# Interleaved row-to-tile mapping for the edge path, with the block and batch plan, table and output DMAs and their semaphore counts, and one scratch alias adapted to it

A Trainium2 kernel in raw Bass, reviewed for correctness before it was run.

## The reference

~~~python
import numpy as np
import jax
import jax.numpy as jnp
def _softmax(x, axis=-1):
    return jax.nn.softmax(x, axis=axis)
def _gelu(x):
    return jax.nn.gelu(x, approximate=True)
def _silu(x):
    return jax.nn.silu(x)
def _sigmoid(x):
    return jax.nn.sigmoid(x)
def _layernorm(x, axis=-1, eps=1e-05):
    m = jnp.mean(x, axis=axis, keepdims=True)
    v = jnp.var(x, axis=axis, keepdims=True)
    return (x - m) / jnp.sqrt(v + eps)
def _scatter_add(tgt, idx, src, axis=0):
    return tgt.at[idx].add(src)
def _segment_sum(src, seg, n):
    return jax.ops.segment_sum(src, seg, n)
kernel_name = 'mk_adj_preln_d2_adj_r2_5b7474'
def setup_inputs(seed: int=0):
    np.random.seed(seed)
    _w = jnp.asarray
    def _rec_inputs():
        import jax
        import jax.numpy as jnp
        _gk = jax.random.key(seed)
        x = -0.000929 + 1 * jax.random.normal(jax.random.fold_in(_gk, 1), (4096, 128), jnp.float32)
        _w = (1.0 + jnp.arange(4096, dtype=jnp.float32)) ** (-0.5)
        _w = _w / _w.mean()
        _pij = jnp.clip(0.000976562 * _w[:, None] * _w[None, :], 0.0, 1.0)
        _a = jax.random.uniform(jax.random.fold_in(_gk, 2), (4096, 4096)) < _pij
        adj = _a.astype(jnp.int32)
        return (x, adj)
    x, adj = _rec_inputs()
    def _L0_gnn_setup():
        import jax, jax.numpy as jnp
        import numpy as np
        NEG_INF = -9000000000000000.0
        ALPHA = 0.2
        key = jax.random.key(seed)
        k1, k2, k3, k4 = jax.random.split(key, 4)
        N, F_IN, H, D = (4096, 128, 4, 32)
        h = jax.random.normal(k1, (N, F_IN), dtype=jnp.float32)
        adj = jax.random.randint(k2, (N, N), 0, 2, dtype=jnp.int32)
        W = jax.random.normal(k3, (F_IN, H * D), dtype=jnp.float32) * (1.0 / np.sqrt(F_IN))
        a = jax.random.normal(k4, (1, H, 2 * D), dtype=jnp.float32)
        return {'h': h, 'adj': adj, 'W': W, 'a': a}
    _L0_gnn_all = _L0_gnn_setup()
    _L0_gnn_in = {k: v for k, v in _L0_gnn_all.items() if k in ('W', 'a')}
    del _L0_gnn_all
    def _L1_gnn_setup():
        import jax, jax.numpy as jnp
        import numpy as np
        from jax import lax
        N = 4096
        D = 128
        CHUNK = 128
        key = jax.random.key(seed)
        k1, k2 = jax.random.split(key)
        x = jax.random.normal(k1, (N, D), dtype=jnp.float32)
        adj = jax.random.randint(k2, (N, N), 0, 2, dtype=jnp.int32)
        return {'x': x, 'adj': adj}
    _L1_gnn_all = _L1_gnn_setup()
    _L1_gnn_in = {k: v for k, v in _L1_gnn_all.items() if k in ()}
    del _L1_gnn_all
    return {'x': x, 'adj': adj, 'L0_gnn_W': _L0_gnn_in['W'], 'L0_gnn_a': _L0_gnn_in['a']}
def reference(x, adj, L0_gnn_W, L0_gnn_a):
    import jax
    import jax.numpy as jnp
    def _L0_gnn_ref(h, adj, W, a):
        import jax, jax.numpy as jnp
        import numpy as np
        NEG_INF = -9000000000000000.0
        ALPHA = 0.2
        N = h.shape[0]
        H = a.shape[1]
        D = a.shape[2] // 2
        Wh = (h @ W).reshape(N, H, D)
        a_src = a[0, :, :D]
        a_dst = a[0, :, D:]
        s_src = jnp.einsum('nhd,hd->nh', Wh, a_src)
        s_dst = jnp.einsum('nhd,hd->nh', Wh, a_dst)
        e = s_src[:, None, :] + s_dst[None, :, :]
        e = jnp.where(e >= 0, e, ALPHA * e)
        e = jnp.where(adj[:, :, None] > 0, e, NEG_INF)
        attention = jax.nn.softmax(e, axis=1)
        h_prime = jnp.einsum('ijh,jhd->ihd', attention, Wh)
        return jax.nn.elu(h_prime.reshape(N, H * D))
    def _L1_gnn_ref(x, adj):
        import jax, jax.numpy as jnp
        import numpy as np
        from jax import lax
        N = 4096
        D = 128
        CHUNK = 128
        n, d = x.shape
        neg = jnp.finfo(x.dtype).min
        adj_chunks = adj.reshape(n // CHUNK, CHUNK, n)
        def step(carry, a):
            mask = a != 0
            masked = jnp.where(mask[:, :, None], x[None, :, :], neg)
            m = jnp.max(masked, axis=1)
            has_nbr = jnp.any(mask, axis=1)
            out = jnp.where(has_nbr[:, None], m, jnp.zeros((), x.dtype))
            return (carry, out)
        _, out = lax.scan(step, None, adj_chunks)
        return out.reshape(n, d)
    h = jnp.maximum(_layernorm(x, axis=-1), 0.0)
    x = x + _L0_gnn_ref(h, adj, L0_gnn_W, L0_gnn_a)
    h = jnp.maximum(_layernorm(x, axis=-1), 0.0)
    x = x + _L1_gnn_ref(h, adj)
    return x
_drawn_inputs = setup_inputs
def setup_inputs(seed=0):
    import zlib
    import numpy as np
    out = dict(_drawn_inputs(seed))
    spreads = {}
    factors = {}
    for name, (base, spread) in spreads.items():
        noise = np.random.default_rng([zlib.crc32(name.encode()), seed]).standard_normal(out[name].shape)
        drawn = base * np.exp(spread * noise) if base else spread * noise
        out[name] = jnp.asarray(drawn.astype(out[name].dtype))
    for name, factor in factors.items():
        out[name] = (out[name] * factor).astype(out[name].dtype)
    return out
~~~

## The kernel before

This version passed the check below.

Parts that the change does not touch are left out, as marked.

~~~python
from contextlib import ExitStack
import concourse.bass as bass
from concourse import mybir
F32 = mybir.dt.float32
I32 = mybir.dt.int32
I16 = mybir.dt.int16
BF16 = mybir.dt.bfloat16
F16 = mybir.dt.float16
ALU = mybir.AluOpType
ACT = mybir.ActivationFunctionType
AX = mybir.AxisListType.X
P = 128
ALPHA = 0.2
NEG_INF = -9000000000000000.0
EPS = 1e-05
class Chain:
    def __init__(self, eng, sem, base=0):
        self.eng, self.sem, self.base, self.n = eng, sem, base, 0
    def step(self, ins):
        self.n += 1
        ins.then_inc(self.sem, 1)
        self.eng.wait_ge(self.sem, self.base + self.n)
def general_path(nc, x, adj, W, a, out):
    N, D = x.shape
    H = a.shape[1]
    HD = a.shape[2] // 2
    T = N // P
    TG = 4
    NGRP = T // TG
    WX = D + 2 * H
    x_v = x.rearrange("(t p) d -> p t d", p=P)
    out_v = out.rearrange("(t p) d -> p t d", p=P)
    with ExitStack() as top:
        def sb(name, shape, dt=F32):
            return top.enter_context(nc.sbuf_tensor(name, shape, dt))
        ps = top.enter_context(nc.psum_tensor("ps", [P, 8, 512], F32))
# ... lines 37 to 57 left out
        def layernorm(tag, load_x):
            with ExitStack() as ctx:
                def sem(name):
                    return ctx.enter_context(nc.semaphore(f"{tag}_{name}"))
# ... lines 62 to 67 left out
                @block.sync
                def _(sp):
                    if load_x:
                        sp.dma_start(wx[:, 0:D], W).then_inc(w_in, 16)
                        sp.dma_start(abc[:, :], a.rearrange("o h k -> o (h k)").broadcast_to([P, 2 * D])).then_inc(w_in, 16)
                        sp.dma_start(xs[:, :, :], x_v).then_inc(x_in, 16)
                @block.gpsimd
                def _(pool):
                    if load_x:
                        nc.gpsimd.memset(ident[:, :], 0.0).then_inc(id0, 1)
                        pool.wait_ge(id0, 1)
                        nc.gpsimd.affine_select(out=ident[:, :], in_=ident[:, :], compare_op=ALU.not_equal, fill=1.0,
                                                base=0, pattern=[[-1, P]], channel_multiplier=1).then_inc(id1, 1)
                G = 8
                NC_ = T // G
                @block.vector
                def _(dve):
                    ch = Chain(dve, chain)
                    if load_x:
                        dve.wait_ge(w_in, 32)
                        for k in range(2):
                            ch.step(nc.vector.tensor_tensor(
                                wa[:, :, k, :], abc[:, :].rearrange("p (h s d) -> p h s d", h=H, s=2)[:, :, k, :],
                                wx[:, 0:D].rearrange("p (h d) -> p h d", h=H), ALU.mult))
                        nc.vector.tensor_reduce(wx[:, D:D + H], wa[:, :, 1, :], AX, ALU.add).then_inc(wx_ready, 1)
                        nc.vector.tensor_reduce(wx[:, D + H:D + 2 * H], wa[:, :, 0, :], AX, ALU.add).then_inc(wx_ready, 1)
                        dve.wait_ge(wx_ready, 2)
                        nc.vector.tensor_copy(wab[:, :, :], wx[:, D:D + H].rearrange("p (h o) -> p h o", o=1).broadcast_to([P, H, P])).then_inc(wx_ready, 1)
                        dve.wait_ge(x_in, 16)
                    for c in range(NC_):
                        g = slice(c * G, c * G + G)
# ... lines 99 to 113 left out
                def _(act):
# ... lines 115 to 121 left out
                    for g in range(NGRP):
                        act.wait_ge(tr_done, g + 1)
                        nc.scalar.copy(hT[:, g * 512:(g + 1) * 512], ps[:, g % 2, :]).then_inc(hT_ready, 1)
                        if load_x:
                            act.wait_ge(mm_done, g + 1)
                            nc.scalar.copy(whx[:, g * TG:g * TG + TG, :].rearrange("p (b k) w -> p b (k w)", b=2),
                                           ps[:, 2 + 2 * (g % 2):4 + 2 * (g % 2), 0:2 * WX]).then_inc(whx_ready, 1)
                    if load_x:
                        for h in range(H):
# ... lines 131 to 161 left out
        def dense_attention():
            with ExitStack() as ctx:
                def sem(name):
                    return ctx.enter_context(nc.semaphore(f"g0_{name}"))
# ... lines 166 to 169 left out
                C = T // 4
                STEPS = 2 + H * 6 + 4
                @block.sync
                def _(sp):
                    with sp.Fori(0, T) as t:
                        sp.wait_ge(tile_done, t + 1)
                        sp.dma_start(adjt[:, :], adj[bass.ds(t * P, P), :]).then_inc(adj_in, 16)
                @block.vector
                def _(dve):
                    nc.vector.memset(hp[:, :], 0.0).then_inc(tile_done, 1)
                    dve.wait_ge(tile_done, 1)
                    with dve.Fori(0, T) as t:
                        ch = Chain(dve, chain, t * STEPS)
                        ch.step(nc.vector.tensor_scalar(scur[:, :], whx[:, bass.ds(t, 1), D + H:D + 2 * H].rearrange("p o h -> p (o h)"), 1.0, None, ALU.mult))
                        dve.wait_ge(adj_in, t * 16 + 16)
                        ch.step(nc.vector.tensor_scalar(negm[:, :], adjt[:, :], -NEG_INF, NEG_INF, ALU.mult, ALU.add))
                        for h in range(H):
# ... lines 187 to 196 left out
                        xt = xs[:, bass.ds(t, 1), :].rearrange("p o d -> p (o d)")
                        nc.vector.tensor_scalar(u[:, 0:D], hp[:, :], 0.0, None, ALU.min).then_inc(elu_in, 1)
                        dve.wait_ge(elu_out, t + 1)
                        ch.step(nc.vector.scalar_tensor_tensor(out=u[:, 0:D], in0=hp[:, :], scalar=0.0, in1=u[:, D:2 * D], op0=ALU.max, op1=ALU.add))
# ... lines 201 to 242 left out
        def dense_max():
            with ExitStack() as ctx:
                def sem(name):
                    return ctx.enter_context(nc.semaphore(f"g1_{name}"))
                NB = 4
# ... lines 248 to 251 left out
                @block.sync
                def _(sp):
                    with sp.Fori(0, N // NB) as i:
                        for b in range(NB):
                            sp.wait_ge(copied, i * NB + NB)
                            sp.dma_start(tb[:, b, :].bitcast(I32), adj[bass.ds(i * NB + b, 1), :].broadcast_to([P, N])).then_inc(mask_in[b], 16)
                    sp.wait_ge(summed, T)
                    sp.dma_start(out_v, hn[:, :, :]).then_inc(out_done, 16)
                    sp.wait_ge(out_done, 16)
                @block.vector
                def _(dve):
# ... lines 263 to 273 left out
                    for t in range(T):
                        dve.wait_ge(tr_done, t + 1)
                        nc.vector.tensor_tensor(hn[:, t, :], ps[:, t % 4, 0:D], xs[:, t, :], ALU.add).then_inc(summed, 1)
                @block.tensor
                def _(pe):
                    pe.wait_ge(copied, N + NB)
                    for t in range(T):
                        if t >= 4:
                            pe.wait_ge(summed, t - 3)
                        nc.tensor.transpose(ps[:, t % 4, 0:P], outT[:, t * P:(t + 1) * P], ident[:, :]).then_inc(tr_done, 1)
        layernorm("ln0", True)
        dense_attention()
        layernorm("ln1", False)
        dense_max()
def edge_batches(tiles):
    blocks = {1: 11, 2: 8, 3: 7, 4: 6, 5: 6}
    def unit(t):
        b = blocks.get(t, 5 if t < 10 else 4 if t < 18 else 3)
        return (t, 0, 1, 24 if t < 4 else 16, 8 if t < 4 else 4 if t < 11 else 2, b)
    hubs = [(0, r, 8, 32, 4, 3) for r in range(8)]
    cuts = [1, 2, 4, 7, 11, 16, 22, 28, tiles]
    return [hubs[0:4], hubs[4:8]] + [[unit(t) for t in range(a, b)] for a, b in zip(cuts, cuts[1:])]
def flat(unit):
    return unit[2] == 1 and unit[3] == 8 * unit[4]
BITS = 8
BIG = 1e30
WORD = 2.0 ** -25
class Plan:
    def __init__(self, tiles):
        self.batches = edge_batches(tiles)
        self.units = [u for b in self.batches for u in b]
        self.n, self.nb = len(self.units), len(self.batches)
        self.unit0, self.size, self.at, self.block0, self.free_after = [], [], [], [], []
        self.off = []
        self.unit_block0 = []
        n = un = 0
        for k, batch in enumerate(self.batches):
            size = sum(u[5] for u in batch)
            self.unit0.append(un)
            un += len(batch)
            self.size.append(size)
            self.block0.append(n)
            offs = [sum(u[5] for u in batch[:j]) for j in range(len(batch))]
            self.off.append(offs)
            self.unit_block0 += [n + o for o in offs]
            n += size
        users = [[0, 1]] + [[k] for k in range(2, self.nb)]
        room = [max(sum(self.size[k] for k in u) for u in users[s::3]) for s in range(3)]
        for i, user in enumerate(users):
            at = sum(room[:i % 3])
            for k in user:
                self.at.append(at)
                at += self.size[k]
                self.free_after.append(users[i - 3][-1] if i >= 3 else -1)
        self.ring = sum(room)
        self.word_at, self.word_room = [], 0
        for k, batch in enumerate(self.batches):
            at = 0 if k == self.nb - 1 else self.word_room
            for u in batch:
                self.word_at.append(at)
                at += 8 * u[4]
            self.word_room = max(self.word_room, at)
        self.blocks = n
        self.last = [max(i for i in range(self.n) if self.units[i][0] == t) for t in range(tiles)]
        self.batch_of_unit = [k for k, b in enumerate(self.batches) for _ in b]
    def steps(self, k):
        u = self.batches[min(k, self.nb - 1)][0]
        return u[4] - 1 if flat(u) else 0
    def wide(self, k):
        return self.batches[min(k, self.nb - 1)][0][3] + 7 + self.steps(k)
    def whole(self, k):
        return [] if k == 0 or not 0 <= k < self.nb else [0, 1] if k == 1 else [k]
    def tiles(self, k):
        return sorted({u[0] for j in self.whole(k) for u in self.batches[j]})
def edge_path(nc, x, adj, W, a, out, top, missed):
    N, D = x.shape
    H = a.shape[1]
    HD = a.shape[2] // 2
    T = N // P
    WX = D + 2 * H
    C = N // BITS
    plan = Plan(T)
    RING = plan.ring
    NV, NB, NBT = plan.n, plan.blocks, plan.nb
    MAXB = max(g[5] for g in plan.units)
    NA = 6
    NN = 2
    wh_table = nc.dram_tensor("wh_table", [N, WX], F32).ap()
    h1_table = nc.dram_tensor("h1_table", [N, D], F32).ap()
    x_v = x.rearrange("(t p) d -> p t d", p=P)
    wh_v = wh_table.rearrange("(t p) d -> p t d", p=P)
    h1_v = h1_table.rearrange("(t p) d -> p t d", p=P)
    out_v = out.rearrange("(t p) d -> p t d", p=P)
    def sb(name, shape, dt=F32):
        return top.enter_context(nc.sbuf_tensor(name, shape, dt))
    ps = top.enter_context(nc.psum_tensor("psf", [P, 8, 512], F32))
    ident = sb("identf", [P, P])
    identb = sb("identb", [P, P], BF16)
    iota = sb("iota", [P, P], I16)
    xs = sb("xsf", [P, T, D])
    idx = sb("idx", [P, NB], I32)
    meta = sb("meta", [P, NB, 3])
    kq = sb("kq", [P, NB])
    last_q = sb("last_q", [P, NB])
    keep = sb("keep", [P, NB])
    def edge_attention():
      with ExitStack() as ctx:
        def sbl(name, shape, dt=F32):
            return ctx.enter_context(nc.sbuf_tensor(name, shape, dt))
        def sem(name):
            return ctx.enter_context(nc.semaphore(name))
        U = max(len(b) for b in plan.batches)
        XW = max(len(b) * plan.wide(k) for k, b in enumerate(plan.batches))
        SK = max(sum(u[5] for u in b) * b[0][3] for b in plan.batches)
        UK = max(len(b) * b[0][3] for b in plan.batches)
        SIZE = max(plan.size)
        adjt = sbl("adjf", [P, NA, N // 2], I32)
        Rm = sbl("Rm", [P, RING, P], BF16)
        OQ = sbl("OQ", [P, RING, P])
        G = sbl("G", [P, RING, WX])
# ... lines 394 to 397 left out
        whsum = G[:, 40:44, 0:D]
        hTb = OQ[:, 0:8, :]
        whx = OQ[:, 24:24 + -(-T * WX // P), :].rearrange("p a b -> p (a b)")[:, 0:T * WX].rearrange("p (t w) -> p t w", w=WX)
        tri = sbl("tri", [P, P])
# ... lines 402 to 408 left out
        X = sbl("X", [P, 2, XW])
# ... lines 410 to 428 left out
        prod = E2[:, 0:SK]
        wsel = sbl("wsel", [P, max(len(b) * b[0][3] for b in plan.batches if 8 * b[0][4] > b[0][3])])
        mv = sbl("mv", [P, 8, H])
        mrow = sbl("mrow", [P, U, H])
# ... lines 433 to 439 left out
        den = sbl("den", [P, U, H])
        hp = sbl("hp_f", [P, U, D])
        ex = sbl("ex", [P, U, D])
        dnone = sbl("dnone", [P, U, P])
        h1b = sbl("h1b", [P, U, D])
        mwh = sbl("mwh", [P, D + H])
        stats = sbl("stats", [P, 8, 6])
        agg = sbl("agg", [P, T, 2])
        veps = sbl("veps", [P, T])
        rstd = sbl("rstd", [P, T])
        half = sbl("half", [P, T])
        bias = sbl("bias", [P, T])
        wx = OQ[:, 60:62, :].rearrange("p a b -> p (a b)")[:, 0:WX]
        abc = OQ[:, 8:10, :].rearrange("p a b -> p (a b)")
        wa = OQ[:, 10:12, :].rearrange("p a b -> p (a b)").rearrange("p (h s d) -> p h s d", h=H, s=2)
        w_in, x_in = sem("w_in"), [sem(f"x_in{c}") for c in range(4)]
        adj_in = [sem(f"adj_in{b}") for b in range(NA)]
        packed, words_used, words_summed = sem("packed"), sem("words_used"), sem("words_summed")
        consts, pchain, chain = sem("consts"), sem("pchain"), sem("chain")
        packw_ready, wx_ready = sem("packw_ready"), sem("wx_ready")
        var0_ready, rstd0_ready, c0_ready = sem("var0_ready"), sem("rstd0_ready"), sem("c0_ready")
        tr0_done, hT_ready, mm0_done, whx_ready = sem("tr0_done"), sem("hT_ready"), sem("mm0_done"), sem("whx_ready")
        wh_stored, ident_ready, summed, c0_pool = sem("wh_stored"), sem("ident_ready"), sem("summed"), sem("c0_pool")
        mean_done, mean_ready, s_copied = sem("mean_done"), sem("mean_ready"), sem("s_copied")
        x_ready, off_done, r_ready, xb_ready = sem("x_ready"), sem("off_done"), sem("r_ready"), sem("xb_ready")
# ... lines 465 to 469 left out
        d_ready, p_ready, g_ready, agg_done = sem("d_ready"), sem("p_ready"), sem("g_ready"), sem("agg_done")
        ag_ready = sem("ag_ready")
        hp_ready, ex_ready, var1_ready, rstd1_ready = sem("hp_ready"), sem("ex_ready"), sem("var1_ready"), sem("rstd1_ready")
        h1_ready, h1_stored = sem("h1_ready"), sem("h1_stored")
        block = ctx.enter_context(nc.Block("edges0"))
        oq_n = [0]
        for k in range(NBT):
            oq_n.append(oq_n[-1] + -(-plan.size[k] // 8))
        gat_need, tot = [], [0, 0]
        for k in range(NBT):
            tot[k % 2] += 16 * plan.size[k]
            gat_need.append(tot[k % 2])
        POINTS = 4
        POOL_LN = T // 8 - 1
        NCONST = 1 + BITS + 8 + 1
        TAKE = [3, 4, 4, 4, 4, 4, 4, 4]
        TAKE += [T - 1 - sum(TAKE)]
        def taken(k, j):
            if k < 0:
                return plan.last[0] + 1
            part = TAKE[k] * (j + 1) // POINTS if k < len(TAKE) and (k or j >= 2) else 0
            tiles = sum(TAKE[:k]) + part
            return plan.last[min(tiles, T - 1)] + 1
        def words_done(k, j):
            return max([t for t in range(T) if plan.last[t] < taken(k, j)], default=-1)
        def words_free(k, j):
            return min(words_done(k, j) + 2, T - 1)
        assert all(taken(k, POINTS - 2) >= plan.unit0[k + 1] + len(plan.batches[k + 1]) for k in range(NBT - 1))
        @block.sync
        def _(sp):
            sp.dma_start(wx[:, 0:D], W).then_inc(w_in, 16)
            sp.dma_start(abc[:, :], a.rearrange("o h k -> o (h k)").broadcast_to([P, 2 * D])).then_inc(w_in, 16)
            def load_adj(m):
                if m >= NA:
                    sp.wait_ge(packed, (m - NA) // 2 + 1)
                t, c = m // 2, (m % 2) * (N // 2)
                sp.dma_start(adjt[:, m % NA, :], adj[t * P:(t + 1) * P, c:c + N // 2]).then_inc(adj_in[m % NA], 16)
            for c in range(4):
                g = slice(c * T // 4, (c + 1) * T // 4)
                sp.dma_start(xs[:, g, :], x_v[:, g, :]).then_inc(x_in[c], 16)
                if c in (1, 2):
                    load_adj(c - 1)
            for m in range(2, 2 * T):
                load_adj(m)
        @block.gpsimd
        def _(pool):
            ch = Chain(pool, pchain)
            ch.step(nc.gpsimd.memset(ident[:, :], 0.0))
            nc.gpsimd.affine_select(out=ident[:, :], in_=ident[:, :], compare_op=ALU.not_equal, fill=1.0,
                                    base=0, pattern=[[-1, P]], channel_multiplier=1).then_inc(ident_ready, 1)
            nc.gpsimd.memset(half[:, :], -0.5).then_inc(consts, 1)
            for k in range(BITS):
# ... lines 522 to 538 left out
            nc.gpsimd.affine_select(out=tri[:, :], in_=tri[:, :], compare_op=ALU.is_gt, fill=0.0,
                                    base=0, pattern=[[1, P]], channel_multiplier=-1).then_inc(consts, 1)
            pool.wait_ge(consts, NCONST)
            for c in range(4):
                g = slice(c * T // 4, (c + 1) * T // 4)
                pool.wait_ge(var0_ready, c + 1)
                for t in range(c * T // 4, c * T // 4 + POOL_LN):
                    last = nc.gpsimd.tensor_scalar(hn[:, t, :], xs[:, t, :], agg[:, t, 0:1], 0.0, ALU.subtract, ALU.max)
                last.then_inc(c0_pool, 1)
                nc.gpsimd.tensor_tensor(rstd[:, g], veps[:, g], half[:, g], ALU.pow).then_inc(rstd0_ready, 1)
            for g in range(1, T // 4):
                pool.wait_ge(whx_ready, 4 * g + 4)
                nc.gpsimd.tensor_tensor(whsum, whx[:, 0:4, 0:D] if g == 1 else whsum, whx[:, 4 * g:4 * g + 4, 0:D], ALU.add
                                        ).then_inc(summed, 1)
                pool.wait_ge(summed, g)
            pool.wait_ge(wh_stored, 16 * (T // 4))
            for k in range(NBT + 3):
                tl = plan.tiles(k - 3)
                if tl:
                    pool.wait_ge(var1_ready, 2 * (k - 3))
                    g = slice(tl[0], tl[-1] + 1)
                    ch.step(nc.gpsimd.tensor_tensor(rstd[:, g], veps[:, g], half[:, g], ALU.pow))
                    nc.gpsimd.tensor_tensor(bias[:, g], bias[:, g], rstd[:, g], ALU.mult).then_inc(rstd1_ready, 1)
                if k < NBT:
                    pool.wait_ge(idx_ready, k + 1)
                    if plan.free_after[k] >= 0:
                        pool.wait_ge(agg_done, plan.tiles(plan.free_after[k])[-1] + 1)
                    for b in range(plan.size[k]):
                        n = plan.block0[k] + b
                        pool.indirect_dma_start(G[:, plan.at[k] + b, :], None, wh_table,
                                                bass.IndirectOffsetOnAxis(ap=idx[:, n:n + 1], axis=0)
                                                ).then_inc(gathered[k % 2], 16)
        @block.scalar
        def _(act):
            def sum_words(t):
                act.wait_ge(words_used, plan.last[t] + 1)
                nc.scalar.activation(ps[:, t % 2, :], ps[:, t % 2, :], ACT.Copy, accum_out=sums[:, t:t + 1]).then_inc(words_summed, 1)
            def wh_out(g):
                act.wait_ge(mm0_done, g + 1)
                if g % 2 == 0:
                    act.wait_ge(rstd0_ready, g // 2 + 1)
                for k in range(4):
                    t = 4 * g + k
                    w = ps[:, 2 + 2 * (g % 2) + k // 2, (k % 2) * WX:(k % 2 + 1) * WX]
                    nc.scalar.activation(whx[:, t, :], w, ACT.Copy, scale=rstd[:, t:t + 1]).then_inc(whx_ready, 1)
            def store_wh(g):
                act.wait_ge(whx_ready, 4 * g + 4)
                act.dma_start(wh_v[:, 4 * g:4 * g + 4, :], whx[:, 4 * g:4 * g + 4, :]).then_inc(wh_stored, 16)
            for g in range(T // 4 + 1):
                if g < T // 4:
                    act.wait_ge(tr0_done, g + 1)
                    if g >= 2:
                        act.wait_ge(mm0_done, g - 1)
                    nc.scalar.copy(hTb[:, 4 * (g % 2):4 * (g % 2) + 4, :], ps[:, 6 + g % 2, :].rearrange("p (k q) -> p k q", k=4)
                                   ).then_inc(hT_ready, 1)
                if g >= 1:
                    wh_out(g - 1)
                if g >= 2:
                    store_wh(g - 2)
            store_wh(T // 4 - 1)
            summed_to = -1
            def sum_words_to(last):
                nonlocal summed_to
                while summed_to < min(last, T - 1):
                    summed_to += 1
                    sum_words(summed_to)
            def diagonals(k):
                tl = plan.tiles(k)
                if tl:
                    act.wait_ge(none_ready, k)
# ... lines 609 to 612 left out
            def distances(k):
                for u in range(len(plan.batches[k])):
                    n, B = plan.unit0[k] + u, plan.batches[k][u][5]
                    act.wait_ge(mid_ready, k + 1)
# ... lines 617 to 619 left out
            def one_hots(k):
                for j in range(0, plan.size[k], 8):
                    nb = min(8, plan.size[k] - j)
                    act.wait_ge(oqt_done, oq_n[k] + j // 8 + 1)
                    if k == 0 and j == 0:
                        act.wait_ge(s_copied, 1)
                    nc.scalar.copy(OQ[:, plan.at[k] + j:plan.at[k] + j + nb, :],
                                   ps[:, 5 - 2 * ((oq_n[k] + j // 8) % 2), :].bitcast(BF16)[:, 0:nb * P].rearrange("p (b q) -> p b q", q=P)
                                   ).then_inc(oq_ready, 1)
            def exponentials(k):
                for j in plan.whole(k):
                    act.wait_ge(d_ready, j + 1)
                    bl = slice(plan.at[j], plan.at[j] + plan.size[j])
                    nc.scalar.activation(G[:, bl, D:D + H], dq[:, bl, :], ACT.Exp).then_inc(p_ready, 1)
            def elus(k):
                tl = plan.tiles(k)
                if tl:
                    act.wait_ge(hp_ready, k)
                    nc.scalar.activation(ex[:, 0:len(tl), :], hp[:, 0:len(tl), :], ACT.Exp).then_inc(ex_ready, 1)
            def sums_out(k):
                for j, t in enumerate(plan.tiles(k)):
                    act.wait_ge(agg_done, t + 1)
                    if k - 1 >= 1:
                        act.wait_ge(hp_ready, k - 1)
                    nc.scalar.copy(ag[:, j, :], ps[:, 6 + t % 2, 0:D + H]).then_inc(ag_ready, 1)
            def h1_out(f):
                tl = plan.tiles(f)
                if tl:
                    act.wait_ge(rstd1_ready, f)
                    if f >= 2:
                        act.wait_ge(h1_stored, 16 * (f - 1))
                    for j, t in enumerate(tl):
                        nc.scalar.activation(h1b[:, j, :], xs[:, t, :], ACT.Relu, bias=bias[:, t:t + 1],
                                             scale=rstd[:, t:t + 1]).then_inc(h1_ready, 1)
                    act.wait_ge(h1_ready, tl[-1] + 1)
                    act.dma_start(h1_v[:, tl[0]:tl[-1] + 1, :], h1b[:, 0:len(tl), :]).then_inc(h1_stored, 16)
            sum_words_to(words_done(-1, POINTS - 1))
            for k in range(NBT + 3):
                elus(k - 3)
                diagonals(k - 2)
                if k < NBT:
                    distances(k)
                sum_words_to(words_done(k, 0))
                exponentials(k - 2)
                if k < NBT:
                    one_hots(k)
                sum_words_to(words_done(k, 1))
                if k == 1:
                    act.wait_ge(wh_stored, 16 * (T // 4))
                    act.wait_ge(mean_done, 1)
                    nc.scalar.copy(mwh[:, 0:D], ps[:, 7, 0:D]).then_inc(mean_ready, 1)
                sums_out(k - 2)
                sum_words_to(words_done(k, 2))
                h1_out(k - 3)
                sum_words_to(words_done(k, 3))
            act.wait_ge(h1_stored, 16 * (NBT - 1))
        @block.tensor
        def _(pe):
            def pack(t):
                if t >= 2:
                    pe.wait_ge(words_summed, t - 1)
                o = ps[:, t % 2, :]
                for k in range(BITS):
                    m = 2 * t + k // 4
                    if k % 4 == 0:
                        pe.wait_ge(adj_in[m % NA], 16 * (m // NA + 1))
                    bits = adjt[:, m % NA, (k % 4) * C:(k % 4 + 1) * C].bitcast(F16).rearrange("p (c h) -> p c h", h=2)[:, :, 0]
                    nc.tensor.matmul(o, packw[:, k, :], bits, start=(k == 0), stop=False)
                nc.tensor.matmul(o, ones_b[:, :], cnum[:, :], start=False, stop=True).then_inc(packed, 1)
# ... lines 689 to 745 left out
            def select(k):
                W_ = plan.wide(k)
# ... lines 748 to 808 left out
        def _(dve):
            ch = Chain(dve, chain)
            step = ch.step
            V = nc.vector
            def mark(ins):
                ch.n += 1
                ins.then_inc(chain, 1)
                return ch.n
            def need(n):
                dve.wait_ge(chain, n)
# ... lines 819 to 826 left out
            def spread(ap, n, k):
                return ap.rearrange("p (b o) -> p b o", o=1).broadcast_to([P, n, k])
            dve.wait_ge(ident_ready, 1)
            for k in range(BITS):
                V.tensor_scalar(packw[:, k, :], ident[:, :], float(1 << (8 + k)), None, ALU.mult).then_inc(packw_ready, 1)
            V.tensor_copy(identb[:, :], ident[:, :]).then_inc(packw_ready, 1)
            dve.wait_ge(w_in, 32)
            ab = abc[:, :].rearrange("p (h s d) -> p h s d", h=H, s=2)
            for k in range(2):
                n = mark(V.tensor_tensor(wa[:, :, k, :], ab[:, :, k, :], wx[:, 0:D].rearrange("p (h d) -> p h d", h=H), ALU.mult))
            need(n)
            V.tensor_reduce(wx[:, D:D + H], wa[:, :, 1, :], AX, ALU.add).then_inc(wx_ready, 1)
            V.tensor_reduce(wx[:, D + H:D + 2 * H], wa[:, :, 0, :], AX, ALU.add).then_inc(wx_ready, 1)
            V.memset(mwh[:, D:D + H], 1.0).then_inc(mean_ready, 1)
            for c in range(4):
                dve.wait_ge(x_in[c], 16)
                ts = range(c * T // 4, (c + 1) * T // 4)
                for t in ts:
                    n = mark(V.bn_stats(stats[:, t % 8, :], xs[:, t, :]))
                need(n)
                for t in ts:
                    n = mark(V.bn_aggr(agg[:, t, :], stats[:, t % 8, :]))
                need(n)
                g = slice(ts[0], ts[-1] + 1)
                V.tensor_scalar(veps[:, g], agg[:, g, 1], EPS, None, ALU.add).then_inc(var0_ready, 1)
                for t in ts[POOL_LN:]:
                    last = V.tensor_scalar(hn[:, t, :], xs[:, t, :], agg[:, t, 0:1], 0.0, ALU.subtract, ALU.max)
                last.then_inc(c0_ready, 1)
            dve.wait_ge(consts, NCONST)
            words_at = {}
            def take_words(k, j):
                for v in range(0 if k < 0 else taken(k, j - 1), taken(k, j)):
                    t, r, F, _, GR, _ = plan.units[v]
                    b = plan.batch_of_unit[v]
# ... lines 861 to 868 left out
            def extract(k):
                batch = plan.batches[k]
                nu, K, GR = len(batch), batch[0][3], batch[0][4]
                wdk = wd[:, plan.word_at[plan.unit0[k]]:][:, 0:nu * 8 * GR].rearrange("p (u w) -> p u w", u=nu)
                dve.wait_ge(words_used, plan.unit0[k] + nu)
# ... lines 874 to 924 left out
            def rows_of_edges(k):
# ... lines 926 to 945 left out
                if plan.free_after[k] >= 0:
                    dve.wait_ge(agg_done, plan.tiles(plan.free_after[k])[-1] + 1)
                yield
                need(n)
# ... lines 950 to 952 left out
                for u in range(nu):
                    B = batch[u][5]
# ... lines 955 to 1001 left out
            def scores(k):
                K, S = plan.batches[k][0][3], plan.size[k]
# ... lines 1004 to 1036 left out
            def less_max(k):
                dve.wait_ge(mback_done, k)
                n0 = 0
                for j in plan.whole(k):
                    S = plan.size[j]
# ... lines 1042 to 1044 left out
                    yield from apart(V.tensor_tensor(dq[:, at, :], e[:, at, :], dq[:, at, :], ALU.subtract))
                    V.tensor_scalar(dq[:, at, :], dq[:, at, :], 0.0, None, ALU.min).then_inc(d_ready, 1)
                    n0 += S
            def weigh(k):
# ... lines 1049 to 1132 left out
    def edge_max():
      with ExitStack() as ctx:
        def sbl(name, shape, dt=F32):
            return ctx.enter_context(nc.sbuf_tensor(name, shape, dt))
        def sem(name):
            return ctx.enter_context(nc.semaphore(name))
        NG = 12
# ... lines 1140 to 1145 left out
        S = sbl("S", [P, 5, P])
        Sb = sbl("Sb", [P, 4, P])
        OL = sbl("OL", [P, 6, P])
# ... lines 1149 to 1156 left out
        LASTB = {plan.unit_block0[i] + plan.units[i][5] - 1: i for i in range(NV)}
        FIRSTB = {plan.unit_block0[i]: i for i in range(NV)}
        @block.gpsimd
        def _(pool):
            for n in range(NB):
                if n >= NG:
                    pool.wait_ge(tr_done, n - NG + 1)
                pool.indirect_dma_start(G1[:, n % NG, :], None, h1_table,
                                        bass.IndirectOffsetOnAxis(ap=idx[:, n:n + 1], axis=0)).then_inc(found[n % NG], 16)
# ... lines 1166 to 1217 left out
        def _(dve):
            V = nc.vector
# ... lines 1220 to 1228 left out
            for n in range(NB + 7):
                if n < NB:
# ... lines 1231 to 1234 left out
                    if n:
                        dve.wait_ge(scan_done, n)
                    start = 0.0 if n in FIRSTB else S[:, (n - 1) % 5, P - 1:P]
                    V.tensor_tensor_scan(S[:, n % 5, :], Fl[:, n % 3, :], ps[:, 1 + n % 2, 0:P], start, ALU.mult, ALU.max
                                         ).then_inc(scan_done, 1)
# ... lines 1240 to 1244 left out
                if m in LASTB:
# ... lines 1246 to 1249 left out
                    if F > 1:
                        if r == 0:
                            last = V.tensor_copy(pl[:, 0, :], o)
                        else:
                            last = V.tensor_tensor(pl[:, 0, :], pl[:, 0, :], o, ALU.max)
                        last.then_inc(pool_used, 1)
                        dve.wait_ge(pool_used, i + 1)
                        if r == F - 1:
                            V.tensor_tensor(rows_out[:, t, :], pl[:, 0, :], xs[:, t, :], ALU.add).then_inc(out_ready, 1)
                    else:
                        V.tensor_tensor(rows_out[:, t, :], o, xs[:, t, :], ALU.add).then_inc(pool_used, 1)
        @block.sync
        def _(sp):
            for t in range(T):
                sp.wait_ge(pool_used, plan.last[t] + 1)
                if t == 0:
                    sp.wait_ge(out_ready, 1)
                sp.dma_start(out_v[:, t, :], rows_out[:, t, :]).then_inc(stored, 16)
            sp.wait_ge(stored, 16 * T)
    edge_attention()
    edge_max()
def gnn_kernel(nc, x, adj, W, a, out):
    with ExitStack() as kept:
        missed = kept.enter_context(nc.sbuf_tensor("missed", [P, 4], F32))
        with ExitStack() as top:
            edge_path(nc, x, adj, W, a, out, top, missed)
        gap = nc.values_load(missed[0:1, 3:4].bitcast(I32), min_val=0, max_val=1 << 24)
        with nc.If(gap > 0):
            general_path(nc, x, adj, W, a, out)
_INS = ['x', 'adj', 'L0_gnn_W', 'L0_gnn_a']
_OUTS = [((4096, 128), 'float32')]
def kernel(**inputs):
# ... lines 1282 to 1287 left out
    for name in _INS:
        a = _np.ascontiguousarray(inputs[name])
        arrays[f"in_{name}_dram"] = a
        args.append(nc.dram_tensor(f"in_{name}_dram", a.shape, _mybir.dt.from_np(a.dtype), kind="ExternalInput").ap())
    for i, (shape, dtype) in enumerate(_OUTS):
        dt = _mybir.dt.from_np(_np.dtype(dtype))
        args.append(nc.dram_tensor(f"out_{i}_dram", shape, dt, kind="ExternalOutput").ap())
    gnn_kernel(nc, *args)
    r = _run(nc, [arrays], core_ids=[0])
    got = tuple(r.results[0][f"out_{i}_dram"] for i in range(len(_OUTS)))
    return got[0]
~~~

## The change

Node degree falls with row index, so the change deals the rows of tiles 4–9 and 10–31 out in an interleaved order, giving the tiles of one group nearly equal edge counts. Fewer 128-edge blocks per tile are then enough: 5 for tiles 4–9 and 3 from tile 10 on. `tile_rows` yields the DRAM views for this mapping, and every load of `x` and `adj` and every store of `wh_table`, `h1_table` and `out` goes through it, while the tables stay in node order so that gather indices do not change. The batch cuts follow the group edge at 10, the semaphore targets count the new DMA pieces, and `wx` moves because the ring is smaller.

~~~diff
--- before.py
+++ after.py
@@ -284,15 +284,24 @@
         layernorm("ln0", True)
         dense_attention()
         layernorm("ln1", False)
         dense_max()
+ROW_GROUPS = [(0, 1), (1, 2), (2, 3), (3, 4), (4, 10), (10, 32)]
+def tile_rows(table, t0, t1):
+    pieces = []
+    for a, b in ROW_GROUPS:
+        lo, hi = max(a, t0), min(b, t1)
+        if lo < hi:
+            rows = table[a * P:b * P, :].rearrange("(p g) d -> p g d", g=b - a)
+            pieces.append((slice(lo, hi), rows[:, lo - a:hi - a, :]))
+    return pieces
 def edge_batches(tiles):
-    blocks = {1: 11, 2: 8, 3: 7, 4: 6, 5: 6}
+    blocks = {1: 11, 2: 8, 3: 7}
     def unit(t):
-        b = blocks.get(t, 5 if t < 10 else 4 if t < 18 else 3)
+        b = blocks.get(t, 5 if t < 10 else 3)
         return (t, 0, 1, 24 if t < 4 else 16, 8 if t < 4 else 4 if t < 11 else 2, b)
     hubs = [(0, r, 8, 32, 4, 3) for r in range(8)]
-    cuts = [1, 2, 4, 7, 11, 16, 22, 28, tiles]
+    cuts = [1, 2, 4, 7, 10, 16, 22, 28, tiles]
     return [hubs[0:4], hubs[4:8]] + [[unit(t) for t in range(a, b)] for a, b in zip(cuts, cuts[1:])]
 def flat(unit):
     return unit[2] == 1 and unit[3] == 8 * unit[4]
 BITS = 8
@@ -359,12 +368,8 @@
     NA = 6
     NN = 2
     wh_table = nc.dram_tensor("wh_table", [N, WX], F32).ap()
     h1_table = nc.dram_tensor("h1_table", [N, D], F32).ap()
-    x_v = x.rearrange("(t p) d -> p t d", p=P)
-    wh_v = wh_table.rearrange("(t p) d -> p t d", p=P)
-    h1_v = h1_table.rearrange("(t p) d -> p t d", p=P)
-    out_v = out.rearrange("(t p) d -> p t d", p=P)
     def sb(name, shape, dt=F32):
         return top.enter_context(nc.sbuf_tensor(name, shape, dt))
     ps = top.enter_context(nc.psum_tensor("psf", [P, 8, 512], F32))
     ident = sb("identf", [P, P])
@@ -448,9 +453,9 @@
         veps = sbl("veps", [P, T])
         rstd = sbl("rstd", [P, T])
         half = sbl("half", [P, T])
         bias = sbl("bias", [P, T])
-        wx = OQ[:, 60:62, :].rearrange("p a b -> p (a b)")[:, 0:WX]
+        wx = OQ[:, 12:14, :].rearrange("p a b -> p (a b)")[:, 0:WX]
         abc = OQ[:, 8:10, :].rearrange("p a b -> p (a b)")
         wa = OQ[:, 10:12, :].rearrange("p a b -> p (a b)").rearrange("p (h s d) -> p h s d", h=H, s=2)
         w_in, x_in = sem("w_in"), [sem(f"x_in{c}") for c in range(4)]
         adj_in = [sem(f"adj_in{b}") for b in range(NA)]
@@ -478,8 +483,12 @@
         gat_need, tot = [], [0, 0]
         for k in range(NBT):
             tot[k % 2] += 16 * plan.size[k]
             gat_need.append(tot[k % 2])
+        NWH = sum(len(tile_rows(wh_table, t, t + 4)) for t in range(0, T, 4))
+        h1_parts = [0]
+        for k in range(1, NBT):
+            h1_parts.append(h1_parts[-1] + len(tile_rows(h1_table, plan.tiles(k)[0], plan.tiles(k)[-1] + 1)))
         POINTS = 4
         POOL_LN = T // 8 - 1
         NCONST = 1 + BITS + 8 + 1
         TAKE = [3, 4, 4, 4, 4, 4, 4, 4]
@@ -502,12 +511,13 @@
             def load_adj(m):
                 if m >= NA:
                     sp.wait_ge(packed, (m - NA) // 2 + 1)
                 t, c = m // 2, (m % 2) * (N // 2)
-                sp.dma_start(adjt[:, m % NA, :], adj[t * P:(t + 1) * P, c:c + N // 2]).then_inc(adj_in[m % NA], 16)
+                (_, rows), = tile_rows(adj, t, t + 1)
+                sp.dma_start(adjt[:, m % NA, :], rows[:, 0, c:c + N // 2]).then_inc(adj_in[m % NA], 16)
             for c in range(4):
-                g = slice(c * T // 4, (c + 1) * T // 4)
-                sp.dma_start(xs[:, g, :], x_v[:, g, :]).then_inc(x_in[c], 16)
+                for ts, rows in tile_rows(x, c * T // 4, (c + 1) * T // 4):
+                    sp.dma_start(xs[:, ts, :], rows).then_inc(x_in[c], 16)
                 if c in (1, 2):
                     load_adj(c - 1)
             for m in range(2, 2 * T):
                 load_adj(m)
@@ -550,9 +560,9 @@
                 pool.wait_ge(whx_ready, 4 * g + 4)
                 nc.gpsimd.tensor_tensor(whsum, whx[:, 0:4, 0:D] if g == 1 else whsum, whx[:, 4 * g:4 * g + 4, 0:D], ALU.add
                                         ).then_inc(summed, 1)
                 pool.wait_ge(summed, g)
-            pool.wait_ge(wh_stored, 16 * (T // 4))
+            pool.wait_ge(wh_stored, 16 * NWH)
             for k in range(NBT + 3):
                 tl = plan.tiles(k - 3)
                 if tl:
                     pool.wait_ge(var1_ready, 2 * (k - 3))
@@ -582,9 +592,10 @@
                     w = ps[:, 2 + 2 * (g % 2) + k // 2, (k % 2) * WX:(k % 2 + 1) * WX]
                     nc.scalar.activation(whx[:, t, :], w, ACT.Copy, scale=rstd[:, t:t + 1]).then_inc(whx_ready, 1)
             def store_wh(g):
                 act.wait_ge(whx_ready, 4 * g + 4)
-                act.dma_start(wh_v[:, 4 * g:4 * g + 4, :], whx[:, 4 * g:4 * g + 4, :]).then_inc(wh_stored, 16)
+                for ts, rows in tile_rows(wh_table, 4 * g, 4 * g + 4):
+                    act.dma_start(rows, whx[:, ts, :]).then_inc(wh_stored, 16)
             for g in range(T // 4 + 1):
                 if g < T // 4:
                     act.wait_ge(tr0_done, g + 1)
                     if g >= 2:
@@ -646,14 +657,15 @@
                 tl = plan.tiles(f)
                 if tl:
                     act.wait_ge(rstd1_ready, f)
                     if f >= 2:
-                        act.wait_ge(h1_stored, 16 * (f - 1))
+                        act.wait_ge(h1_stored, 16 * h1_parts[f - 1])
                     for j, t in enumerate(tl):
                         nc.scalar.activation(h1b[:, j, :], xs[:, t, :], ACT.Relu, bias=bias[:, t:t + 1],
                                              scale=rstd[:, t:t + 1]).then_inc(h1_ready, 1)
                     act.wait_ge(h1_ready, tl[-1] + 1)
-                    act.dma_start(h1_v[:, tl[0]:tl[-1] + 1, :], h1b[:, 0:len(tl), :]).then_inc(h1_stored, 16)
+                    for ts, rows in tile_rows(h1_table, tl[0], tl[-1] + 1):
+                        act.dma_start(rows, h1b[:, ts.start - tl[0]:ts.stop - tl[0], :]).then_inc(h1_stored, 16)
             sum_words_to(words_done(-1, POINTS - 1))
             for k in range(NBT + 3):
                 elus(k - 3)
                 diagonals(k - 2)
@@ -664,16 +676,16 @@
                 if k < NBT:
                     one_hots(k)
                 sum_words_to(words_done(k, 1))
                 if k == 1:
-                    act.wait_ge(wh_stored, 16 * (T // 4))
+                    act.wait_ge(wh_stored, 16 * NWH)
                     act.wait_ge(mean_done, 1)
                     nc.scalar.copy(mwh[:, 0:D], ps[:, 7, 0:D]).then_inc(mean_ready, 1)
                 sums_out(k - 2)
                 sum_words_to(words_done(k, 2))
                 h1_out(k - 3)
                 sum_words_to(words_done(k, 3))
-            act.wait_ge(h1_stored, 16 * (NBT - 1))
+            act.wait_ge(h1_stored, 16 * h1_parts[NBT - 1])
         @block.tensor
         def _(pe):
             def pack(t):
                 if t >= 2:
@@ -838,9 +850,9 @@
             V.tensor_reduce(wx[:, D:D + H], wa[:, :, 1, :], AX, ALU.add).then_inc(wx_ready, 1)
             V.tensor_reduce(wx[:, D + H:D + 2 * H], wa[:, :, 0, :], AX, ALU.add).then_inc(wx_ready, 1)
             V.memset(mwh[:, D:D + H], 1.0).then_inc(mean_ready, 1)
             for c in range(4):
-                dve.wait_ge(x_in[c], 16)
+                dve.wait_ge(x_in[c], 16 * len(tile_rows(x, c * T // 4, (c + 1) * T // 4)))
                 ts = range(c * T // 4, (c + 1) * T // 4)
                 for t in ts:
                     n = mark(V.bn_stats(stats[:, t % 8, :], xs[:, t, :]))
                 need(n)
@@ -1263,9 +1275,10 @@
             for t in range(T):
                 sp.wait_ge(pool_used, plan.last[t] + 1)
                 if t == 0:
                     sp.wait_ge(out_ready, 1)
-                sp.dma_start(out_v[:, t, :], rows_out[:, t, :]).then_inc(stored, 16)
+                (_, rows), = tile_rows(out, t, t + 1)
+                sp.dma_start(rows[:, 0, :], rows_out[:, t, :]).then_inc(stored, 16)
             sp.wait_ge(stored, 16 * T)
     edge_attention()
     edge_max()
 def gnn_kernel(nc, x, adj, W, a, out):
~~~

## The check

The check is the build for the chip, then a run in the instruction-level simulator with its race detector on. The run must end, and the outputs must be finite and agree with the reference within bounds. The ways it can end:

A. it passes
B. a data race: two accesses to the same memory (SBUF, PSUM or DRAM) that nothing orders, a PSUM bank conflict among them
C. a semaphore race: a wait that different increments can meet, or an increment or clear that is not ordered with a wait and can change what the wait sees
D. deadlock or hang: instructions wait on each other for ever, whether the build finds the cycle, the simulator stops, or the run times out
E. NaN or inf turns up in an output or on the way
F. wrong values: finite, but they differ from the reference by more than the check allows
G. a read of memory that was never written or still holds another tile's data, or an access out of bounds
H. the build refuses the kernel: no space, an operand or instruction that the hardware rules do not allow, or a check of the builder such as low-precision accumulation
I. the chip stops the program with an error

## The review, before the run

**Mapping.** Tile t of group (a, b) holds row `a*P + p*(b-a) + (t-a)`. The loads of `xs` and `adjt` and the stores of `wh_table`, `h1_table` and `out` all use it. Gather indices are columns of `adj`, and the tables stay in node order. The mean of Wh does not depend on row order. Safe.

**DMA counts.**
- `x_in`: the quarters have 5, 2, 1 and 1 pieces. The vector wait is `16 * len(tile_rows(...))`. Safe.
- `wh_stored`: the groups of four have 4, 1, 2, 1, 1, 1, 1, 1 pieces, so NWH = 12. Pool and ACT both wait for 192. Safe.
- `h1_parts` = 0, 1, 2, 4, 5, 6, 7, 8, 9, 10. `h1_out(f)` waits for every earlier piece before it rewrites `h1b`. Safe.
- The single-piece unpack `(_, rows), =` holds for any one tile.

**Ring and aliases.**
- Batch sizes are 12, 12, 11, 15, 15, 15, 18, 18, 18, 12. The rooms are 24 + 18 + 18, so RING = 60.
- `whx` covers OQ 24:58 and fits. The old `wx` at 60:62 would not.
- The new `wx` at 12:14 misses `hTb` (0:8), `abc` (8:10), `wa` (10:12) and `whx`. `one_hots(1)` overwrites it only after ACT has waited for every `mm0_done`. Safe.
- `whsum` at G 40:44 now meets batch 3 from block 42. It already met that batch at block 43 before.

**Schedule.** The assert on `taken(k, POINTS - 2)` holds: 10, 14, 18, 22, 26, 30, 34, 38, 39 units against 8, 9, 11, 14, 17, 23, 29, 35, 39.

**Capacity.** Expected edges are about 568 per tile in 4–9 against 640, and about 332 per tile in 10–31 against 384. Tight but plausible.

**Least trusted: batch 6.** The cut moved from 11 to 10, but `unit` still says `4 if t < 11 else 2`. Batch [10, 16) therefore starts with tile 10 at GR = 4, while tiles 11–15 have GR = 2. The old cuts put every GR = 4 tile before 11, so each batch was uniform.

`extract` takes the first unit's shape for the whole batch: `nu, K, GR = len(batch), batch[0][3], batch[0][4]`. It then views `wd[...][:, 0:nu * 8 * GR]` as `(u w)`. `Plan` lays words out per unit with `at += 8 * u[4]`.

Batch 6 starts at word 640:
- tile 10 occupies 640:672;
- tiles 11–15 occupy 16 words each, up to 752;
- `extract(6)` reads 6 × 32 = 192 words, 640:832, with stride 32.

Unit 0 is right. Unit 1 (tile 11) sees the words of tiles 11 and 12. Unit 2 (tile 12) sees 13 and 14, unit 3 sees 15 and 16, unit 4 sees 17 and 18, and unit 5 sees 19 and 20.

The slice stays inside `wd` (room 944). By `taken(5, 2)` = 30 units those later tiles have already been taken, so no uninitialised or out-of-range read is expected. The column numbers stay legal, so the gathers stay in bounds.

The result is wrong neighbour lists for at least tiles 11–15, in attention and again in the max. Each of these units also meets about 660 edges with room for 384. Many late rows lose every edge, and their softmax denominator may be zero unless it is guarded in code not shown.

**Fallback.** `with nc.If(gap > 0)` runs the dense path when edges are missed, which could still give the right output. The calculation of `missed` is not shown. In a signed total-minus-found difference the foreign edges that are added would count as found. A separate block-overflow test or a per-tile comparison would fire and rescue the result.

**Numerics.** Otherwise unchanged.

Chances: A 0.27, B 0.03, C 0.02, D 0.04, E 0.17, F 0.37, G 0.05, H 0.03, I 0.02.

Forecast: F

## The result

The version produced NaN or inf.

~~~text
NonfiniteError: den has 36608 nonfinite elements, 37.23958333333333%
~~~

## The repair

A later version passed the same check. Against the failing version:

~~~diff
--- before.py
+++ after.py
@@ -292,19 +292,19 @@
         lo, hi = max(a, t0), min(b, t1)
         if lo < hi:
             rows = table[a * P:b * P, :].rearrange("(p g) d -> p g d", g=b - a)
             pieces.append((slice(lo, hi), rows[:, lo - a:hi - a, :]))
     return pieces
 def edge_batches(tiles):
     blocks = {1: 11, 2: 8, 3: 7}
     def unit(t):
         b = blocks.get(t, 5 if t < 10 else 3)
-        return (t, 0, 1, 24 if t < 4 else 16, 8 if t < 4 else 4 if t < 11 else 2, b)
+        return (t, 0, 1, 24 if t < 4 else 16, 8 if t < 4 else 4 if t < 10 else 2, b)
     hubs = [(0, r, 8, 32, 4, 3) for r in range(8)]
     cuts = [1, 2, 4, 7, 10, 16, 22, 28, tiles]
     return [hubs[0:4], hubs[4:8]] + [[unit(t) for t in range(a, b)] for a, b in zip(cuts, cuts[1:])]
 def flat(unit):
     return unit[2] == 1 and unit[3] == 8 * unit[4]
 BITS = 8
 BIG = 1e30
 WORD = 2.0 ** -25
 class Plan:
~~~

## Why

**The fault.** Two lines of the plan disagree. The change moved a batch boundary from 11 to 10, in `cuts = [1, 2, 4, 7, 10, 16, 22, 28, tiles]`. It left `4 if t < 11 else 2` in `unit`. Batch 6 therefore holds tile 10 with GR = 4 and tiles 11–15 with GR = 2.

`Plan` lays out words per unit, `at += 8 * u[4]`: 32 words for tile 10, 16 for each of the others. `extract` takes one shape for the whole batch, `nu, K, GR = len(batch), batch[0][3], batch[0][4]`, and views `wd` with a stride of `8 * GR` = 32. Batches 0 to 5 use 640 words, so batch 6 starts there:

- stored: tile 10 at 640, then tiles 11 to 15 at 672, 688, 704, 720 and 736;
- read: units 0 to 5 at 640, 672, 704, 736, 768 and 800, 32 words each.

Unit 0 is right. Unit 1 gets the words of tiles 11 and 12, and unit 2 those of 13 and 14. Units 3, 4 and 5 get those of 15 and 16, 17 and 18, 19 and 20.

**From there to the message.** Each of units 1–5 meets about 664 edges and has 3 × 128 = 384 places. `tri` keeps its values (presumably ones; the line that fills it is left out) where the column index exceeds the partition. As a matmul's stationary operand that would give a prefix count over rows, which suggests that edges are placed in row order and the late rows lose all of theirs. A row with no edge has an empty softmax denominator.

`den` is `[P, U, H]` with U = 6, so it has 768 rows of four heads. The reported 37.2396 % is exactly 286 of 768 rows. The printed count, 36608, implies a total of 98304, which is 32 times the 3072 entries. A read of `den` broadcast over the HD = 32 columns of each head would count that way, but the line is left out, so only the ratio is used here.

An estimate (not run) comes close. With degree falling as the inverse square root of the row, 384 places are used up near row 65, leaving about 63 empty rows in each of five units, some 315. About a tenth of those truly have no neighbour in their own tile. `mwh`, whose last H columns are set to 1.0, and `dnone` look like a path that serves such rows. If that path goes by the tile's own rows, which the lines shown do not settle, some 280 remain.

**The repair.** The only changed line makes it `4 if t < 10 else 2`. Every unit of batch 6 then has 16 words, so the stride read equals the stride stored. `flat` also becomes true for the batch's first unit, as it already was for the others, and `steps` and `wide` follow it. This cures the cause; it adds no guard or clamp that would only hide the message.

`tile_rows`, `ROW_GROUPS`, the smaller block counts, the DMA semaphore counts and the move of `wx` are the same in the passing version. So none of them by itself makes the check fail.

**Not settled.** The lines that compute `den`, decide which rows count as having none, and place edges are left out. Whether the non-finite entries are a reciprocal of zero, or arise a step earlier, is not shown. The message does not name a batch; batch 6 follows from the plan and the ratio.

## On a chip

The wrong strides are fixed when the program is built, so a chip would read the same foreign words and compute wrong neighbour lists for at least tiles 11–15, and probably non-finite values too. Whether `with nc.If(gap > 0)` would then replace the output cannot be told, because the lines that compute `missed` are left out. This rests on the code; no chip run is shown.

## The review in hindsight

The review named the cause, down to the 32-against-16 stride, and chose another letter. It wrote that many late rows lose every edge and that "their softmax denominator may be zero unless it is guarded in code not shown", then gave F 0.37 and E 0.17.

The step that went wrong was letting an unseen guard outweigh that finding. The visible lines hint at what the guard serves: `mwh[:, D:D + H]` set to 1.0 and `dnone` point to rows with no neighbours at all. Most of the rows lost here do have neighbours but find no place, and a guard for the first kind need not catch the second. The test itself is left out, so this could be weighed but not decided.

The fallback paragraph had a firmer flaw. It allowed that a separate overflow test or a per-tile comparison "would fire and rescue the result" through the dense path. The check also fails on NaN or inf on the way, and `edge_path` runs before `gap` is read. Once an empty denominator had given a non-finite value, a rescue could not have led to a pass, so that path was weak support for A.

## What to carry to other kernels

When code takes one shape from the first member of a group, check after any change of the grouping that all members still share that shape. Search for every threshold that used to coincide with the moved boundary, and compare the stride stored with the stride read, in numbers. When lost entries can empty a denominator, expect a non-finite value on the way before a wrong output, and do not count on a later fallback to hide it.
